# A change to a kernel

A Trainium2 kernel in raw Bass. Each change is traced through the code before it is run; then its result is given, and at the end why.

## The inputs

From the reference program:

~~~python
kernel_name = 'mk_dlrm_tower_d1_rec_r8_51d1a9'
~~~

The reference program's inputs, by name, type and shape:

~~~text
dense_ctx: float32 [512, 16]
ids: int32 [512, 8]
tbl_0: float32 [1250, 1024]
tbl_1: float32 [1250, 1024]
tbl_2: float32 [1250, 1024]
tbl_3: float32 [1250, 1024]
tbl_4: float32 [12500, 1024]
tbl_5: float32 [1250, 1024]
tbl_6: float32 [1250, 1024]
tbl_7: float32 [1250, 1024]
W_top1: float32 [1040, 512]
b_top1: float32 [512]
W_top2: float32 [512, 256]
b_top2: float32 [256]
W_top3: float32 [256, 1]
L0_rec_Wn1: float32 [1024, 1024]
L0_rec_bn1: float32 [1024]
L0_rec_Wn2: float32 [1024, 1024]
L0_rec_bn2: float32 [1024]
L0_rec_Wa1: float32 [2048, 1024]
L0_rec_ba1: float32 [1024]
L0_rec_Wa2: float32 [1024, 1024]
L0_rec_ba2: float32 [1024]
L0_rec_Wo1: float32 [2048, 1024]
L0_rec_bo1: float32 [1024]
L0_rec_Wo2: float32 [1024, 1024]
L0_rec_bo2: float32 [1024]
L0_rec_not_idx: int32 [2]
L0_rec_and_pairs: int32 [2, 2]
L0_rec_or_pairs: int32 [1, 2]
~~~

## The kernel

This version passes the check below. Parts that the changes do not touch are left out, as marked.

~~~python
from contextlib import ExitStack
import concourse.bass as bass
from concourse import mybir
ALU = mybir.AluOpType
ACT = mybir.ActivationFunctionType
AX = mybir.AxisListType
F32 = mybir.dt.float32
F32R = mybir.dt.float32r
I32 = mybir.dt.int32
P = 128
B = 512
H = 1024
KT = H // P
BT = B // P
NF = 8
# ... lines 16 to 26 stand in the diff
U_N1, U_REST, U_SLOT = 8, 16, 24
# ... lines 28 to 43 stand in the diff
        used = [base]
        def place(name, shape, dt, at=None):
            size = 4
            for n in shape[1:]:
                size *= n
            if at is None:
                at = used[0]
                used[0] += (size + 31) // 32 * 32
            return nc.alloc_sbuf_tensor_at(name, shape, dt, offset=at)
        SPLIT = 2 * KT * B * 4
        area = [used[0] + i * SPLIT for i in range(4)]
        used[0] += 4 * SPLIT
        at_a, at_b, at_c, at_d = area
        xs = [place("x0_split", [P, 2, KT, B], F32R, at_a), place("x1_split", [P, 2, KT, B], F32R, at_b)]
        us = [place("u0_split", [P, 2, KT, B], F32R, at_c), place("u1_split", [P, 2, KT, B], F32R, at_d)]
        not_out = place("not_out", [P, 2, KT, B], F32, at_a)
        slot_split = [place("slot_even", [P, 2, KT, B], F32R, at_b), place("slot_odd", [P, 2, KT, B], F32R, at_c)]
        or_split = place("or_split", [P, 2, KT, B], F32R, at_a)
        and_split = place("and_split", [P, 2, KT, B], F32R, at_b)
        z_split = place("z_split", [P, 2, KT, B], F32R, at_c)
        rows1 = place("rows_input1", [P, BT, H], F32, at_d)
        partial = place("partial", [P, KT, B], F32, at_d)
        and_sum = place("and_sum", [P, KT, B], F32, at_d + SPLIT // 2)
        h1_split = place("h1_split", [P, 2, D1 // P, B], F32R, at_d)
        h2 = place("h2", [P, D2 // P, B], F32, at_d + SPLIT // 2)
        y = place("y", [1, B], F32, at_d + SPLIT // 2 + D2 // P * B * 4)
        at_rows = used[0]
# ... lines 71 to 79 stand in the diff
        vec = place("vec", [P, NV], F32)
        z_bias = place("z_bias", [P, KT], F32)
        ids_sb = place("ids_sb", [P, BT, NF], I32)
        fields_i = place("fields_i", [P, NSLOT], I32)
        fields_f = place("fields_f", [P, NSLOT], F32)
        field_no = place("field_no", [P, NF], F32)
# ... lines 86 to 100 stand in the diff
        w_row = place("w_row", [P, NF], F32)
        rest_row = place("rest_row", [P, BT, NF], F32)
        rest_idx = place("rest_idx", [P, BT, NF], I32)
        w_not = place("w_not", [P, 2, NF], F32)
        w_t = place("w_t", [P, 2], F32)
        not_same = place("not_same", [P, 1], F32)
# ... lines 107 to 109 left out
        acc = [ctx.enter_context(nc.psum_tensor(f"acc{i}", [P, B], F32)) for i in range(MB)]
        tps = [ctx.enter_context(nc.psum_tensor(f"tps{i}", [P, BT, P], F32)) for i in range(TB)]
        def sem(name):
            return ctx.enter_context(nc.semaphore(name))
        ids_in = sem("ids_in")
        vec_in = sem("vec_in")
        dense_in = sem("dense_in")
        raw_in = [sem(f"raw_in{i}") for i in range(RR)]
        w_hi = sem("w_hi")
        w_lo = sem("w_lo")
# ... lines 120 to 139 stand in the diff
        or_hi = sem("or_hi")
# ... lines 141 to 151 stand in the diff
            sp.dma_start(ids_sb[:], ids.rearrange("(t p) f -> p t f", p=P)).then_inc(ids_in, 16)
            sp.dma_start(fields_i[:], fields.partition_broadcast(P)).then_inc(ids_in, 16)
            def load(chunk, c, r, first=False):
                if not first:
                    sp.wait_ge(w_lo, c - 1)
# ... lines 157 to 162 stand in the diff
                    load(i * 2 + r, i * 2 + r, r)
            with sp.Fori(16, 40) as i:
                for r in range(RR):
                    load(i * 2 + (r - 16), i * 2 + r, r)
            for c in range(80, N_CHUNK):
                load(c - 16, c, c % RR)
            sp.wait_ge(y_set, 1)
            sp.dma_start(out.rearrange("b o -> o b"), y[:]).then_inc(stored, 16)
            sp.wait_ge(stored, 16)
        @block.gpsimd
        def _(pool):
            for f in range(NF):
                pool.memset(offs[:, f:f + 1], float(offsets[f]))
                pool.memset(field_no[:, f:f + 1], float(f))
            pool.memset(ident[:], 0.0).then_inc(consts_set, 1)
            pool.wait_ge(consts_set, 1)
            pool.affine_select(out=ident[:], in_=ident[:], compare_op=ALU.not_equal, fill=1.0, base=0,
                               pattern=[[-1, P]], channel_multiplier=1).then_inc(consts_set, 1)
            def gather(dst, src, idx, landed):
                pool.indirect_dma_start(dst, None, src, bass.IndirectOffsetOnAxis(ap=idx, axis=0),
                                        bounds_check=src.shape[0] - 1, oob_is_err=False).then_inc(landed, 16)
# ... lines 184 to 192 stand in the diff
                r = n % REST_RING
                if n >= REST_RING:
                    pool.wait_ge(rest_summed, n - REST_RING + 1)
                gather(rest_ring[:, r, :], table, rest_idx[:, n // NF, n % NF:n % NF + 1], rest_in[r])
# ... lines 197 to 225 stand in the diff
                for n in ns:
                    if n >= TB:
                        pe.wait_ge(tr_free[n % TB], n // TB)
                    for t in range(BT):
                        src = rows[:, n // 4, t, n % 4 * P:(n % 4 + 1) * P] if n < KT else rows1[:, t, (n - KT) * P:(n - KT + 1) * P]
                        ins = pe.transpose(tps[n % TB][:, t, :], src, ident[:])
                    ins.then_inc(tr_done, 1)
            def rest_units(t):
                pe.wait_ge(rest_summed, NF * (t + 1))
                for q in range(2):
# ... lines 236 to 244 stand in the diff
                if k == 2:
                    pe.wait_ge(rows_in[1], 64)
                    input_units(range(4, 8))
                if k == 6:
                    pe.wait_ge(rows1_in, 64)
                    input_units(range(8, 12))
                pe.wait_ge(tr_free[k % TB], k // TB + 1)
                for g in range(2):
                    if k == 0:
                        pe.wait_ge(w_lo, g + 1)
                    ins = product(g, g, xs[0], k, k, k == 0, k == KT - 1)
                    if k == KT - 1:
                        ins.then_inc(mm_done, 1)
            input_units(range(12, 16))
            for g in range(2, 16):
                f, c = g % 4 // 2, g % 8 // 4 * 2 + g % 2
                if g in REST_TR:
                    rest_units(REST_TR.index(g))
                pe.wait_ge(w_lo, g // 8 * 4 + c + 1)
                if g >= MB:
                    pe.wait_ge(acc_free[g % MB], g // MB)
                for k in range(KT):
                    if g == 2:
                        pe.wait_ge(tr_free[k % TB], (KT + k) // TB + 1)
                    ins = product(g % MB, c, xs[f], k, k, k == 0, k == KT - 1)
                ins.then_inc(mm_done, 1)
            for g in range(16):
# ... lines 272 to 302 stand in the diff
                    for part, x in enumerate((and_split, or_split)):
                        w = 2 * u + part
                        pe.wait_ge(w_lo, hh * 8 + (C_L2 + w + 1))
                        for k in range(KT):
                            if part == 0 and k == 0:
                                pe.wait_ge(and_lo, KT)
                            if part == 1 and k in (0, KT - 1):
                                pe.wait_ge(acc_free[2 + k // (KT - 1)], S_L2 // MB)
                            ins = product(u, w % 4, x, k, k, part + k == 0, part == 1 and k == KT - 1)
                    ins.then_inc(mm_done, 1)
            for j in range(D1 // P):
                pe.wait_ge(w_lo, C_T1 + j + 1)
                pe.wait_ge(acc_free[j], (S_T1 + j) // 4)
                pe.wait_ge(acc_free[2], S_T1 // MB)
                for k in range(KT - 1):
                    product(j, j, z_split, k, k, k == 0, False)
            pe.wait_ge(dense_lo, 1)
# ... lines 320 to 329 stand in the diff
                pe.wait_ge(acc_free[k], S_T2 // MB)
                if k == 0:
                    pe.wait_ge(acc_free[1], S_T2 // MB)
                for j in range(D2 // P):
                    ins = product(j, C_T2 % WR, h1_split, k, j * K2 + k, k == 0, k == K2 - 1)
                    if k == K2 - 1:
                        ins.then_inc(mm_done, 1)
            pe.wait_ge(vec_in, 16)
            pe.wait_ge(acc_free[2], (S_T3) // 4)
            for k in range(D2 // P):
                pe.wait_ge(acc_free[k], S_T2 // MB + 1)
                ins = pe.matmul(acc[2][0:1, :], vec[:, V_W3 + k:V_W3 + k + 1], h2[:, k, :], start=k == 0, stop=k == D2 // P - 1)
            ins.then_inc(mm_done, 1)
        @block.scalar
        def _(act):
            def weights_hi(r, rw, landed, steps=None):
                act.wait_ge(raw_in[rw], landed)
                if steps is not None:
                    act.wait_ge(mm_done, steps)
                act.copy(w_split[:, r, 0, :], w_raw[:, rw, :]).then_inc(w_hi, 1)
            def chunk_hi(c, steps=None):
                weights_hi(c % WR, c % RR, 16 * (c // RR + 1), steps)
            def slot_chunk_hi(s, h):
                weights_hi((h + 3) % WR, (h + 3) % RR, s * 64 + 16 * ((C_PAIR + h + 3) // RR + 1),
# ... lines 354 to 359 stand in the diff
                act.wait_ge(tr_done, n + 1)
                operand_hi(xs[n // KT], n % KT)
                if n == KT - 1:
                    chunk_hi(2)
                    chunk_hi(3)
            act.wait_ge(vec_in, 16)
            def move_rest(t):
                for q in range(2):
                    n = U_REST + 2 * t + q
                    act.wait_ge(tr_done, n + 1)
                    act.copy(z_add[:, 4 * q:4 * q + 4, t * P:(t + 1) * P], tps[n % TB][:]).then_inc(tr_free[n % TB], 1)
            for g in range(16):
# ... lines 372 to 377 left out
                act.wait_ge(mm_done, g + 1)
                bias = vec[:, V_N1 + j:V_N1 + j + 1]
                act.activation(us[f][:, 0, j, :], acc[g % MB][:], ACT.Relu, bias=bias)
                act.activation(acc[g % MB][:], acc[g % MB][:], ACT.Relu, bias=bias).then_inc(hid_hi, 1)
            for g in range(16):
                u, f, j = g % 8, g % 4 // 2, g // 4 * 2 + g % 2
                if u in SPLIT_AT:
                    c = KT + g // 8 * 4 + SPLIT_AT[u]
                    chunk_hi(c, steps_of_not_chunk(c - WR))
                if S_N2 + g in REST_TR:
                    move_rest(REST_TR.index(S_N2 + g))
                act.wait_ge(mm_done, S_N2 + g + 1)
# ... lines 390 to 403 stand in the diff
            for i in range(2):
# ... lines 405 to 412 stand in the diff
            first_operand(4, V_O1)
            act.wait_ge(mm_done, S_PAIR + 5 * KT)
            act.wait_ge(acc_free[MB - 1], (S_PAIR + 4 * KT) // MB)
            for h in range(KT):
                if h < KT - 1:
                    slot_chunk_hi(5, h)
                act.copy(and_split[:, 0, h, :], and_sum[:, h, :]).then_inc(and_hi, 1)
                act.wait_ge(pair_in, 2 * KT + h + 1)
                act.activation(or_split[:, 0, h, :], acc[h % MB][:], ACT.Relu).then_inc(or_hi, 1)
            for j in range(KT):
                for c in (C_L2 + 2 + 2 * j, C_L2 + 3 + 2 * j):
# ... lines 424 to 430 stand in the diff
                chunk_hi(c, S_T1)
            chunk_hi(C_T2, S_T1 + 1)
            for j in range(D1 // P):
                act.wait_ge(mm_done, S_T1 + j + 1)
                bias = vec[:, V_T1 + j:V_T1 + j + 1]
                act.activation(h1_split[:, 0, j, :], acc[j][:], ACT.Relu, bias=bias)
                act.activation(acc[j][:], acc[j][:], ACT.Relu, bias=bias).then_inc(h1_hi, 1)
            for j in range(D2 // P):
                act.wait_ge(mm_done, S_T2 + j + 1)
                act.activation(h2[:, j, :], acc[j][:], ACT.Relu,
                               bias=vec[:, V_T2 + j:V_T2 + j + 1]).then_inc(acc_free[j], 1)
        @block.vector
        def _(dve):
            links = [0]
            def link(ins):
                links[0] += 1
                ins.then_inc(prep, 1)
                dve.wait_ge(prep, links[0])
            def cols(ap, n, *shape):
                return ap.broadcast_to([P, *shape]) if n is None else ap
            dve.wait_ge(consts_set, 1)
            dve.wait_ge(ids_in, 32)
            dve.tensor_copy(fields_f[:], fields_i[:])
# ... lines 454 to 466 stand in the diff
                                  ALU.subtract).then_inc(w_lo, 1)
            def chunk_lo(c):
                lo_of_weights(c % WR, c % RR, c + 1)
            def slot_chunk_lo(s, h):
                lo_of_weights((h + 3) % WR, (h + 3) % RR, s * KT + (C_PAIR + h + 4))
            for c in range(2):
                chunk_lo(c)
            dve.tensor_reduce(paired[:], onehot[:, 2:NSLOT, :].rearrange("p s f -> p f s"), AX.X, ALU.max)
            link(dve.tensor_tensor(notted[:], onehot[:, 0, :], onehot[:, 1, :], ALU.max))
            link(dve.tensor_scalar(remain[:], paired[:], -1.0, 1.0, ALU.mult, ALU.add))
            link(dve.tensor_tensor(w_row[:], remain[:], notted[:], ALU.is_gt))
            link(dve.tensor_scalar(rest_row[:].rearrange("p t f -> p f t"),
                                   w_row[:].unsqueeze(2).broadcast_to([P, NF, BT]), -float(V), float(V), ALU.mult, ALU.add))
            dve.tensor_tensor(rest_idx[:], rest_row[:], row_no[:], ALU.add).then_inc(idx_set, 1)
            def operand_lo(dst, h, made):
                bank = tps[h % TB][:].rearrange("p t b -> p (t b)")
                dve.wait_ge(op_hi, made)
                dve.tensor_tensor(dst[:, 1, h, :], bank, dst[:, 0, h, :].bitcast(F32), ALU.subtract)\
                    .then_inc(tr_free[h % TB], 1)
            for n in range(2 * KT):
                operand_lo(xs[n // KT], n % KT, n + 1)
# ... lines 488 to 503 stand in the diff
            link(dve.tensor_reduce(w_t[:], w_not[:], AX.X, ALU.add))
            dve.tensor_scalar(w_t[:, 1:2], w_t[:, 1:2], not_same[:, 0:1], None, ALU.mult)
            link(dve.tensor_scalar(n_rest[:], n_rest[:], float(NPAIR), None, ALU.add))
            link(dve.reciprocal(inv_count[:], n_rest[:]))
            dve.wait_ge(vec_in, 16)
# ... lines 509 to 584 stand in the diff
                        dve.wait_ge(pair_in, KT + h + 1)
# ... lines 586 to 594 stand in the diff
                dve.wait_ge(and_hi, h + 1)
                dve.tensor_tensor(and_split[:, 1, h, :], and_sum[:, h, :], and_split[:, 0, h, :].bitcast(F32),
                                  ALU.subtract).then_inc(and_lo, 1)
                dve.wait_ge(t_added, 2 * KT)
                dve.tensor_scalar(z_add[:, h, :], z_add[:, h, :], inv_count[:, 0:1], z_bias[:, h:h + 1],
                                  ALU.mult, ALU.add).then_inc(z_fin, 1)
                add_partial(5, h)
                dve.wait_ge(or_hi, h + 1)
                dve.scalar_tensor_tensor(out=or_split[:, 1, h, :], in0=acc[h % MB][:], scalar=0.0,
                                         in1=or_split[:, 0, h, :].bitcast(F32), op0=ALU.max, op1=ALU.subtract)\
                    .then_inc(acc_free[h % MB], 1)
            for j in range(KT):
                for c in (C_L2 + 2 + 2 * j, C_L2 + 3 + 2 * j):
# ... lines 608 to 615 stand in the diff
                                         in1=z_add[:, j, :], op0=ALU.mult, op1=ALU.add).then_inc(z_in, 1)
                dve.wait_ge(z_hi, j + 1)
                dve.tensor_tensor(z_split[:, 1, j, :], acc[j % MB][:], z_split[:, 0, j, :].bitcast(F32),
                                  ALU.subtract).then_inc(acc_free[j % MB], 1)
            for c in (C_T1 + 2, C_T1 + 3, C_T2):
                chunk_lo(c)
            for j in range(D1 // P):
                dve.wait_ge(h1_hi, j + 1)
                dve.tensor_tensor(h1_split[:, 1, j, :], acc[j][:], h1_split[:, 0, j, :].bitcast(F32),
                                  ALU.subtract).then_inc(acc_free[j], 1)
            dve.wait_ge(mm_done, S_T3 + 1)
            dve.tensor_copy(y[:], acc[2][0:1, :]).then_inc(y_set, 1)
def kernel(**inputs):
    import numpy as np
    import concourse.bacc as bacc
    from concourse.bass_utils import run_bass_kernel_spmd
    def chunked(w):
        k, n = w.shape
# ... lines 634 to 655 stand in the diff
    arrays = {n: np.ascontiguousarray(v) for n, v in arrays.items()}
    args = [nc.dram_tensor(n, v.shape, mybir.dt.from_np(v.dtype), kind="ExternalInput").ap() for n, v in arrays.items()]
    out = nc.dram_tensor("out", (B, 1), F32, kind="ExternalOutput").ap()
    program(nc, *args, out, offsets)
    return run_bass_kernel_spmd(nc, [arrays], core_ids=[0]).results[0]["out"]
~~~

## The check

Each version is built for the chip and then run in the instruction-level simulator with its race detector on. The run must end, and the outputs must be finite and agree with the reference within bounds. A version can fail by a data race, a semaphore race, a deadlock, NaN or inf, wrong values, a read of memory that it has not written, or a refusal by the build. The simulator fills memory that was never written with NaN and refuses most reads of bytes that still belong to an earlier tile.

## Change 1, to the kernel above

~~~diff
--- before.py
+++ after.py
@@ -16,11 +16,17 @@
 NSLOT = 8
 NPAIR = 3
 HALF = H // 2
+NQ = 4
+QUAD = P // NQ
+QW = H // NQ
+NG = B // QUAD
+GU = NG // KT
 MB, TB = 4, 4
 WR = 4
 RR = 2
 D1, D2 = 512, 256
 KD = 16
+WARM_UP = 34
 S_N1, S_N2, S_PAIR, S_L2, S_T1, S_T2, S_T3 = 0, 16, 32, 80, 88, 92, 94
 C_PAIR, C_L2, C_T1, C_T2 = 16, 64, 80, 84
 N_CHUNK = 85
@@ -28,16 +34,21 @@
 V_N1, V_N2, V_A1, V_A2, V_O1, V_O2, V_T1, V_T2, V_W3 = 0, 8, 16, 24, 32, 40, 48, 52, 54
 NV = 56
 SPLIT_AT = {0: 3, 3: 4, 4: 5, 7: 6}
-A0_AT = (4, 5, 6, 7, 10, 11, 14, 15)
-REST_AT = (0, 3, 3, 2)
+A0_AT = (6, 7, 8, 9, 10, 11, 14, 15)
+REST_AT = (3, 0, 2, 3)
+REST_TR = (6, 10, 14, 18)
 REST_RING = 3
-REST_TR = (5, 9, 13, 17)
+REST_STEPS, _n = {}, 0
+for _g in range(2, 17):
+    REST_STEPS[_g] = range(_n, _n + REST_AT[_g % 4])
+    _n += REST_AT[_g % 4]
 def steps_of_not_chunk(c):
     layer, j = divmod(c, KT)
     return 16 * layer + j // 2 * 4 + j % 2 + 3
 def program(nc, table, ids, fields, chunks, vectors, dense, w_dense, out, offsets):
     V = table.shape[0]
     chunk_rows = chunks.rearrange("c p n -> (c p) n")
+    quarter_rows = table.rearrange("v (q c) -> (v q) c", q=NQ)
     half_rows = table.rearrange("v (g c) -> (v g) c", g=2)
     with ExitStack() as ctx:
         base = (nc.sbuf_base + 63) // 64 * 64
@@ -71,9 +82,11 @@
         rows = place("rows", [P, 2, BT, HALF], F32)
         rest_ring = place("rest_ring", [P, REST_RING, H], F32, at_rows)
         rest_acc = place("rest_acc", [P, H], F32, at_rows + REST_RING * H * 4)
+        slot_rows = place("slot_rows", [P, NG, KT, QUAD], F32, at_rows)
         dense_raw = place("dense_raw", [KD, B + D1], F32, at_rows)
-        dense_split = place("dense_split", [KD, 2, B + D1], F32R, at_rows + (B + D1) * 4)
+        dense_split = place("dense_split", [3 * QUAD, B + D1], F32R, at_rows + (B + D1) * 4)
         z_add = place("z_add", [P, KT, B], F32)
+        rest_sum = z_add[:, :, B - P:]
         w_raw = place("w_raw", [P, RR, KT * P], F32)
         w_split = place("w_split", [P, WR, 2, KT * P], F32R)
         ident = place("ident", [P, P], F32)
@@ -86,15 +99,21 @@
         offs = place("offs", [P, NF], F32)
         row_no = place("row_no", [P, BT, NF], F32)
         onehot = place("onehot", [P, NSLOT, NF], F32)
-        picked = place("picked", [P, NSLOT, BT, NF], F32)
-        slot_row = place("slot_row", [P, NSLOT, BT], F32)
+        picked = place("picked", [P, 2, BT, NF], F32)
+        in_row = place("in_row", [P, 2, BT], F32)
+        row0_idx = place("row0_idx", [P, 2, BT], I32)
         row1_idx = place("row1_idx", [P, BT], I32)
-        slot_idx = place("slot_idx", [P, NSLOT, 2, BT], I32)
+        ids_q = place("ids_q", [P, NG, NF], I32)
+        row_q = place("row_q", [P, NG, NF], F32)
+        picked_q = place("picked_q", [P, 2 * NPAIR, NG, NF], F32, at_d + SPLIT // 2)
+        slot_row = place("slot_row", [P, 2 * NPAIR, NG], F32)
+        slot_idx = place("slot_idx", [P, 2 * NPAIR, NG], I32)
+        past_end = place("past_end", [P, 1], F32)
         is_t0 = place("is_t0", [P, NSLOT], F32)
         is_t1 = place("is_t1", [P, NSLOT], F32)
-        skip = place("skip", [P, NSLOT], F32)
-        masks = place("masks", [P, NSLOT * 2], I32)
-        mask_now = place("mask_now", [P, 2], I32)
+        which_t = place("which_t", [P, NSLOT], I32)
+        w_sel = place("w_sel", [P, NSLOT], F32)
+        w_emb = place("w_emb", [P, NSLOT], F32)
         paired = place("paired", [P, NF], F32)
         notted = place("notted", [P, NF], F32)
         remain = place("remain", [P, NF], F32)
@@ -120,20 +139,21 @@
         consts_set = sem("consts_set")
         prep = sem("prep")
         idx_set = sem("idx_set")
+        quads_in = sem("quads_in")
         rows_in = [sem(f"rows_in{g}") for g in range(2)]
+        slot_in = [sem(f"slot_in{n}") for n in range(KT)]
+        tp_done = sem("tp_done")
+        selected = sem("selected")
         rows1_in = sem("rows1_in")
         rest_in = [sem(f"rest_in{r}") for r in range(REST_RING)]
         rest_summed = sem("rest_summed")
         tr_done = sem("tr_done")
         tr_free = [sem(f"tr_free{i}") for i in range(TB)]
-        picked0 = sem("picked0")
-        picked1 = sem("picked1")
         op_hi = sem("op_hi")
         mm_done = sem("mm_done")
         acc_free = [sem(f"acc_free{i}") for i in range(MB)]
         hid_hi = sem("hid_hi")
         t_added = sem("t_added")
-        mask_set = sem("mask_set")
         pair_in = sem("pair_in")
         and_hi = sem("and_hi")
         and_lo = sem("and_lo")
@@ -141,11 +161,18 @@
         z_fin = sem("z_fin")
         z_in = sem("z_in")
         z_hi = sem("z_hi")
+        dense_zero = sem("dense_zero")
         dense_hi = sem("dense_hi")
         dense_lo = sem("dense_lo")
         h1_hi = sem("h1_hi")
         y_set = sem("y_set")
         stored = sem("stored")
+        def unit_of(s, h, part):
+            if s == 0:
+                return slot_split[0][:, part, h, :], tps[h % TB][:].rearrange("p t b -> p (t b)")
+            w = GU * QUAD
+            bank = tps[h % TB][:].rearrange("p t b -> p (t b)").rearrange("p (k b) -> p k b", k=KT)
+            return slot_split[s % 2][:, part, :, h * w:(h + 1) * w], bank
         block = ctx.enter_context(nc.Block())
         @block.sync
         def _(sp):
@@ -157,6 +184,8 @@
                 sp.dma_start(w_raw[:, r, :], chunk_rows[bass.ds(chunk * P, P), :]).then_inc(raw_in[r], 16)
             load(0, 0, 0, first=True)
             load(1, 1, 1, first=True)
+            for q in range(NQ):
+                sp.dma_start(ids_q[q * QUAD:(q + 1) * QUAD], ids.rearrange("(g r) f -> r g f", r=QUAD)).then_inc(quads_in, 16)
             sp.dma_start(vec[:], vectors).then_inc(vec_in, 16)
             with sp.Fori(1, 16) as i:
                 for r in range(RR):
@@ -184,9 +213,12 @@
             pool.wait_ge(idx_set, 1)
             for g in range(2):
                 for t in range(BT):
-                    gather(rows[:, g, t, :], half_rows, slot_idx[:, 0, g, t:t + 1], rows_in[g])
+                    gather(rows[:, g, t, :], half_rows, row0_idx[:, g, t:t + 1], rows_in[g])
             for t in range(BT):
                 gather(rows1[:, t, :], table, row1_idx[:, t:t + 1], rows1_in)
+            for q in range(NQ):
+                pool.wait_ge(consts_set, 2 + q)
+                pool.memset(past_end[q * QUAD:(q + 1) * QUAD, :], float(NQ * (V - 1) + q)).then_inc(consts_set, 1)
             pool.wait_ge(idx_set, 2)
             pool.wait_ge(tr_done, KT)
             for n in range(BT * NF):
@@ -197,29 +229,23 @@
             pool.wait_ge(idx_set, 3)
             pool.wait_ge(tr_done, U_SLOT)
             for s in range(2 * NPAIR):
-                for g in range(2):
-                    if s >= 1:
-                        pool.wait_ge(tr_done, U_SLOT + (s - 1) * KT + 4 * (g + 1))
-                    for t in range(BT):
-                        gather(rows[:, g, t, :], half_rows, slot_idx[:, 2 + s, g, t:t + 1], rows_in[g])
-            pool.wait_ge(tr_done, U_SLOT + 6 * KT)
+                for n in range(KT):
+                    if s == 1:
+                        pool.wait_ge(tp_done, KT)
+                    elif s > 1:
+                        pool.wait_ge(tp_done, (s - 1) * KT + n + 1)
+                    for g in range(GU * n, GU * (n + 1)):
+                        gather(slot_rows[:, g].rearrange("p k c -> p (k c)"), quarter_rows,
+                               slot_idx[:, s, g:g + 1], slot_in[n])
+            pool.wait_ge(tp_done, 2 * NPAIR * KT)
+            pool.memset(dense_split[:].bitcast(F32), 0.0).then_inc(dense_zero, 1)
             pool.dma_start(dense_raw[:, 0:B], dense).then_inc(dense_in, 16)
             pool.dma_start(dense_raw[:, B:B + D1], w_dense).then_inc(dense_in, 16)
         @block.tensor
         def _(pe):
-            def unit(src, bank, h):
-                for t in range(BT):
-                    c = h % 4 * P
-                    ins = pe.transpose(tps[bank][:, t, :], src[:, h // 4, t, c:c + P], ident[:])
-                ins.then_inc(tr_done, 1)
-            def slot_unit(s, h, bank):
-                if bank == 0:
-                    pe.wait_ge(rows_in[h // 4], s * 64 + 128)
-                pe.wait_ge(tr_free[bank], s * 2 + (U_SLOT + h) // 4)
-                unit(rows, bank, h)
             def product(bank, w, x, k, wk, start, stop):
                 lhs = [w_split[:, w, p, wk * P:(wk + 1) * P] for p in range(2)]
-                for n, (a, b) in enumerate(((0, 0), (1, 0), (0, 1))):
+                for n, (a, b) in enumerate(((0, 0), (0, 1), (1, 0))):
                     ins = pe.matmul(acc[bank][:], lhs[a], x[:, b, k, :], start=start and n == 0, stop=stop and n == 2)
                 return ins
             def input_units(ns):
@@ -236,9 +262,13 @@
                     n = U_REST + 2 * t + q
                     pe.wait_ge(tr_free[n % TB], n // TB)
                     for h in range(4):
-                        ins = pe.transpose(tps[n % TB][:, h, :], rest_acc[:, (4 * q + h) * P:(4 * q + h + 1) * P], ident[:])
+                        k = 4 * q + h
+                        ins = pe.transpose(tps[n % TB][:, h, :], rest_sum[:, k, :], ident[:])
                     ins.then_inc(tr_done, 1)
             pe.wait_ge(consts_set, 2)
+            pe.wait_ge(w_hi, 1)
+            for _ in range(WARM_UP):
+                pe.transpose(tps[TB - 1][:, 0, :], ident[:], ident[:])
             pe.wait_ge(rows_in[0], 64)
             input_units(range(0, 4))
             for k in range(KT):
@@ -272,31 +302,31 @@
                 u, f, c = g % 8, g % 4 // 2, g % 8 // 4 * 2 + g % 2
                 if S_N2 + g in REST_TR:
                     rest_units(REST_TR.index(S_N2 + g))
-                if g in A0_AT:
-                    slot_unit(0, A0_AT.index(g), A0_AT.index(g) % TB)
                 pe.wait_ge(acc_free[1 + 2 * f], 4)
                 pe.wait_ge(w_lo, KT + g // 8 * 4 + c + 1)
                 pe.wait_ge(acc_free[u % MB], (S_N2 + g) // MB)
                 for k in range(KT):
                     ins = product(u % MB, c, us[f], k, k, k == 0, k == KT - 1)
                 ins.then_inc(mm_done, 1)
-            def slot_steps(s, par, build):
+            def slot_steps(s, par):
                 for h in range(KT):
-                    if build:
-                        slot_unit(s + 1, h, h % 4)
                     pe.wait_ge(w_lo, s * KT + (C_PAIR + h + 1))
-                    pe.wait_ge(acc_free[h % 4], s * 2 + (S_PAIR + h) // 4)
+                    pe.wait_ge(acc_free[h % MB], s * 2 + (S_PAIR + h) // MB)
                     for k in range(KT):
-                        if h == 0 and k in (0, 6, 7):
-                            n = U_SLOT + max(k, 5)
-                            pe.wait_ge(tr_free[n % TB], s * 2 + (n // TB + 1))
-                        ins = product(h % 4, h % 4, slot_split[par], k, k, k == 0, k == KT - 1)
+                        if h == 0 and isinstance(s, int) and s == 0:
+                            if k >= 5:
+                                pe.wait_ge(tr_free[k % TB], (U_SLOT + k) // TB + 1)
+                            elif k == 0:
+                                pe.wait_ge(tr_free[0], (U_SLOT + 4) // TB + 1)
+                        elif h == 0 and k == 0:
+                            pe.wait_ge(tr_free[TB - 1], s * 2 + ((U_SLOT + KT - 1) // TB + 1))
+                        ins = product(h % MB, h % WR, slot_split[par], k, k, k == 0, k == KT - 1)
                     ins.then_inc(mm_done, 1)
-            with pe.Fori(0, 2) as i:
-                slot_steps(i * 2, 0, True)
-                slot_steps(i * 2 + 1, 1, True)
-            slot_steps(4, 0, True)
-            slot_steps(5, 1, False)
+            slot_steps(0, 0)
+            slot_steps(1, 1)
+            with pe.Fori(1, NPAIR) as i:
+                slot_steps(i * 2, 0)
+                slot_steps(i * 2 + 1, 1)
             with pe.Fori(0, 2) as hh:
                 for u in range(4):
                     pe.wait_ge(acc_free[u], hh + S_L2 // 4)
@@ -320,10 +350,8 @@
             pe.wait_ge(acc_free[3], S_T1 // MB)
             for j in range(D1 // P):
                 product(j, j, z_split, KT - 1, KT - 1, False, False)
-                for n, (a, b) in enumerate(((0, 0), (1, 0), (0, 1))):
-                    ins = pe.matmul(acc[j][:], dense_split[:, a, B + j * P:B + (j + 1) * P], dense_split[:, b, 0:B],
-                                    start=False, stop=n == 2)
-                ins.then_inc(mm_done, 1)
+                pe.matmul(acc[j][:], dense_split[:, B + j * P:B + (j + 1) * P], dense_split[:, 0:B],
+                          start=False, stop=True).then_inc(mm_done, 1)
             K2 = D1 // P
             pe.wait_ge(w_lo, C_T2 + 1)
             for k in range(K2):
@@ -354,6 +382,10 @@
                            s * KT + (S_PAIR + h))
             def operand_hi(dst, h):
                 act.copy(dst[:, 0, h, :], tps[h % TB][:].rearrange("p t b -> p (t b)")).then_inc(op_hi, 1)
+            def slot_operand_hi(s, h):
+                act.wait_ge(selected, s * KT + h + 1)
+                dst, bank = unit_of(s, h, 0)
+                act.copy(dst, bank).then_inc(op_hi, 1)
             for c in range(2):
                 chunk_hi(c)
             for n in range(2 * KT):
@@ -390,14 +422,11 @@
                 act.activation(not_out[:, f, j, :], acc[g % MB][:], ACT.Tanh,
                                bias=vec[:, V_N2 + j:V_N2 + j + 1]).then_inc(acc_free[g % MB], 1)
                 if g in A0_AT:
-                    h = A0_AT.index(g)
-                    act.wait_ge(picked1, h + 1)
-                    operand_hi(slot_split[0], h)
+                    slot_operand_hi(0, A0_AT.index(g))
             def first_operand(s, bias_at):
                 for h in range(KT):
                     slot_chunk_hi(s, h)
-                    act.wait_ge(picked1, s * KT + (KT + h + 1))
-                    operand_hi(slot_split[1], h)
+                    slot_operand_hi(s + 1, h)
                     act.wait_ge(mm_done, s * KT + (S_PAIR + h + 1))
                     act.activation(partial[:, h, :], acc[h % MB][:], ACT.Identity,
                                    bias=vec[:, bias_at + h:bias_at + h + 1]).then_inc(acc_free[h % MB], 1)
@@ -405,8 +434,7 @@
                 first_operand(i * 2, V_A1)
                 for h in range(KT):
                     slot_chunk_hi(i * 2 + 1, h)
-                    act.wait_ge(picked1, i * (2 * KT) + (2 * KT + h + 1))
-                    operand_hi(slot_split[0], h)
+                    slot_operand_hi(i * 2 + 2, h)
                     if i == 0:
                         act.wait_ge(pair_in, h + 1)
                         act.activation(and_sum[:, h, :], acc[h % MB][:], ACT.Relu).then_inc(acc_free[h % MB], 1)
@@ -424,7 +452,10 @@
                     chunk_hi(c, S_L2 + j)
                 if j == 4:
                     act.wait_ge(dense_in, 32)
-                    act.copy(dense_split[:, 0, :], dense_raw[:]).then_inc(dense_hi, 1)
+                    act.wait_ge(dense_zero, 1)
+                    act.copy(dense_split[0:KD, :], dense_raw[:])
+                    act.copy(dense_split[QUAD:QUAD + KD, 0:B], dense_raw[:, 0:B])
+                    act.copy(dense_split[2 * QUAD:2 * QUAD + KD, B:], dense_raw[:, B:]).then_inc(dense_hi, 1)
                 act.wait_ge(z_in, j + 1)
                 act.copy(z_split[:, 0, j, :], acc[j % MB][:]).then_inc(z_hi, 1)
             for c in (C_T1 + 2, C_T1 + 3):
@@ -454,13 +485,12 @@
             link(dve.tensor_tensor(row_no[:], ids_sb[:], offs[:].unsqueeze(1).broadcast_to([P, BT, NF]), ALU.add))
             link(dve.tensor_tensor(onehot[:], fields_f[:].unsqueeze(2).broadcast_to([P, NSLOT, NF]),
                                    field_no[:].unsqueeze(1).broadcast_to([P, NSLOT, NF]), ALU.is_equal))
-            first = slice(0, 2)
-            link(dve.tensor_tensor(picked[:, first], onehot[:, first].unsqueeze(2).broadcast_to([P, 2, BT, NF]),
+            link(dve.tensor_tensor(picked[:], onehot[:, 0:2].unsqueeze(2).broadcast_to([P, 2, BT, NF]),
                                    row_no[:].unsqueeze(1).broadcast_to([P, 2, BT, NF]), ALU.mult))
-            link(dve.tensor_reduce(slot_row[:, first], picked[:, first], AX.X, ALU.add))
-            dve.tensor_scalar(slot_idx[:, 0, 0, :], slot_row[:, 0, :], 2.0, None, ALU.mult)
-            dve.tensor_scalar(slot_idx[:, 0, 1, :], slot_row[:, 0, :], 2.0, 1.0, ALU.mult, ALU.add)
-            dve.tensor_copy(row1_idx[:], slot_row[:, 1, :]).then_inc(idx_set, 1)
+            link(dve.tensor_reduce(in_row[:], picked[:], AX.X, ALU.add))
+            dve.tensor_scalar(row0_idx[:, 0, :], in_row[:, 0, :], 2.0, None, ALU.mult)
+            dve.tensor_scalar(row0_idx[:, 1, :], in_row[:, 0, :], 2.0, 1.0, ALU.mult, ALU.add)
+            dve.tensor_copy(row1_idx[:], in_row[:, 1, :]).then_inc(idx_set, 1)
             def lo_of_weights(r, rw, made):
                 dve.wait_ge(w_hi, made)
                 dve.tensor_tensor(w_split[:, r, 1, :], w_raw[:, rw, :], w_split[:, r, 0, :].bitcast(F32),
@@ -488,16 +518,21 @@
                 if n == KT - 1:
                     chunk_lo(2)
                     chunk_lo(3)
+            pairs = (P, 2 * NPAIR, NG)
+            dve.wait_ge(quads_in, 16 * NQ)
+            link(dve.tensor_tensor(row_q[:], ids_q[:], offs[:].unsqueeze(1).broadcast_to([P, NG, NF]), ALU.add))
+            link(dve.tensor_tensor(picked_q[:], onehot[:, 2:].unsqueeze(2).broadcast_to([*pairs, NF]),
+                                   row_q[:].unsqueeze(1).broadcast_to([*pairs, NF]), ALU.mult))
+            dve.tensor_reduce(slot_row[:], picked_q[:], AX.X, ALU.add)
             dve.tensor_scalar(is_t0[:], fields_f[:], fields_f[:, 0:1], None, ALU.is_equal)
             dve.tensor_scalar(is_t1[:], fields_f[:], fields_f[:, 1:2], None, ALU.is_equal)
-            link(dve.tensor_tensor(picked[:], onehot[:].unsqueeze(2).broadcast_to([P, NSLOT, BT, NF]),
-                                   row_no[:].unsqueeze(1).broadcast_to([P, NSLOT, BT, NF]), ALU.mult))
-            dve.tensor_reduce(slot_row[:], picked[:], AX.X, ALU.add)
-            link(dve.tensor_tensor(skip[:], is_t0[:], is_t1[:], ALU.max))
-            link(dve.scalar_tensor_tensor(out=slot_row[:], in0=skip[:].unsqueeze(2).broadcast_to([P, NSLOT, BT]),
-                                          scalar=float(V), in1=slot_row[:], op0=ALU.mult, op1=ALU.add))
-            dve.tensor_scalar(slot_idx[:, 2:, 0, :], slot_row[:, 2:], 2.0, None, ALU.mult)
-            dve.tensor_scalar(slot_idx[:, 2:, 1, :], slot_row[:, 2:], 2.0, 1.0, ALU.mult, ALU.add).then_inc(idx_set, 1)
+            link(dve.tensor_scalar(which_t[:], fields_f[:], fields_f[:, 1:2], None, ALU.is_equal))
+            link(dve.tensor_tensor(w_sel[:], is_t0[:], is_t1[:], ALU.max))
+            link(dve.tensor_scalar(w_emb[:], w_sel[:], -1.0, 1.0, ALU.mult, ALU.add))
+            dve.wait_ge(consts_set, 2 + NQ)
+            link(dve.scalar_tensor_tensor(out=slot_row[:], in0=slot_row[:], scalar=float(1 - V),
+                                          in1=w_emb[:, 2:].unsqueeze(2).broadcast_to(pairs), op0=ALU.add, op1=ALU.mult))
+            dve.tensor_scalar(slot_idx[:], slot_row[:], float(NQ), past_end[:, 0:1], ALU.mult, ALU.add).then_inc(idx_set, 1)
             dve.tensor_reduce(n_rest[:], remain[:], AX.X, ALU.add)
             dve.tensor_scalar(not_same[:], is_t0[:, 1:2], -1.0, 1.0, ALU.mult, ALU.add)
             link(dve.tensor_tensor(w_not[:], onehot[:, 0:2, :], remain[:].unsqueeze(1).broadcast_to([P, 2, NF]), ALU.mult))
@@ -509,76 +544,103 @@
             link(dve.scalar_tensor_tensor(out=z_bias[:], in0=vec[:, V_A2:V_A2 + KT], scalar=2.0,
                                           in1=vec[:, V_O2:V_O2 + KT], op0=ALU.mult, op1=ALU.add))
             link(dve.tensor_scalar(z_bias[:], z_bias[:], inv_count[:, 0:1], None, ALU.mult))
-            dve.tensor_copy(masks[:].rearrange("p (s m) -> p s m", m=2)[:, :, 0], is_t0[:])
-            link(dve.tensor_copy(masks[:].rearrange("p (s m) -> p s m", m=2)[:, :, 1], is_t1[:]))
-            n = 0
+            def rest_sums(g):
+                for n in REST_STEPS.get(g, ()):
+                    t, fld = divmod(n, NF)
+                    row, w = rest_ring[:, n % REST_RING, :], w_row[:, fld:fld + 1]
+                    dve.wait_ge(rest_in[n % REST_RING], 16 * (n // REST_RING + 1))
+                    if n > 0:
+                        dve.wait_ge(rest_summed, n)
+                    if fld == 0:
+                        ins = dve.tensor_scalar(rest_acc[:], row, w, None, ALU.mult)
+                    elif fld < NF - 1:
+                        ins = dve.scalar_tensor_tensor(out=rest_acc[:], in0=row, scalar=w, in1=rest_acc[:],
+                                                       op0=ALU.mult, op1=ALU.add)
+                    else:
+                        if t >= 1:
+                            dve.wait_ge(tr_done, U_REST + 2 * t)
+                        for q in range(NQ):
+                            part = slice(q * QW, (q + 1) * QW)
+                            ins = dve.scalar_tensor_tensor(
+                                out=rest_sum[:, :, q * QUAD:(q + 1) * QUAD],
+                                in0=row[:, part].rearrange("p (k c) -> p k c", k=KT), scalar=w,
+                                in1=rest_acc[:, part].rearrange("p (k c) -> p k c", k=KT), op0=ALU.mult, op1=ALU.add)
+                    ins.then_inc(rest_summed, 1)
             for g in range(16):
                 u, f, j = g % 8, g % 4 // 2, g // 4 * 2 + g % 2
                 if u in SPLIT_AT and g > 0:
                     chunk_lo(g // 8 * 4 + SPLIT_AT[u])
-                for _ in range(REST_AT[g % 4]):
-                    t, fld = divmod(n, NF)
-                    row, w = rest_ring[:, n % REST_RING, :], w_row[:, fld:fld + 1]
-                    dve.wait_ge(rest_in[n % REST_RING], 16 * (n // REST_RING + 1))
-                    if fld == 0:
-                        if t >= 1:
-                            dve.wait_ge(tr_done, U_REST + 2 * t)
-                        ins = dve.tensor_scalar(rest_acc[:], row, w, None, ALU.mult)
-                    else:
-                        dve.wait_ge(rest_summed, n)
-                        ins = dve.scalar_tensor_tensor(out=rest_acc[:], in0=row, scalar=w, in1=rest_acc[:],
-                                                       op0=ALU.mult, op1=ALU.add)
-                    ins.then_inc(rest_summed, 1)
-                    n += 1
+                rest_sums(g)
                 dve.wait_ge(hid_hi, g + 1)
                 dve.tensor_tensor(us[f][:, 1, j, :], acc[g % MB][:], us[f][:, 0, j, :].bitcast(F32), ALU.subtract)\
                     .then_inc(acc_free[g % MB], 1)
-            def pick(m, h, so_far):
-                bank = tps[h % TB][:].rearrange("p t b -> p (t b)")
-                dve.copy_predicated(bank, mask_now[:, m:m + 1].broadcast_to([P, B]), not_out[:, m, h, :])\
-                    .then_inc((picked0, picked1)[m], 1)
-                if m == 0:
-                    dve.wait_ge(picked0, so_far)
-            def set_masks(s):
-                dve.tensor_copy(mask_now[:], masks[:, 2 * s + 4:2 * s + 6]).then_inc(mask_set, 1)
-                dve.wait_ge(mask_set, s + 1)
-            set_masks(0)
+            def transpose(s, h):
+                if s == 0:
+                    if h == 0:
+                        for n in range(KT):
+                            dve.wait_ge(slot_in[n], 16 * GU)
+                    src, dst = slot_rows[:, :, h, :], tps[h % TB][:].rearrange("p t b -> p (t b)")
+                    dst = dst.rearrange("p (g r) -> p g r", g=NG)
+                else:
+                    dve.wait_ge(slot_in[h], 16 * GU * (s + 1))
+                    src = slot_rows[:, h * GU:(h + 1) * GU]
+                    dst = tps[h % TB][:].rearrange("p t b -> p (t b)").rearrange("p (k g r) -> p g k r", k=KT, g=GU)
+                dve.transpose(dst, src).then_inc(tp_done, 1)
+            def select(s, h, which):
+                dve.wait_ge(tp_done, s * KT + h + 1)
+                bank = unit_of(s, h, 0)[1]
+                blocks = not_out[:].rearrange("p m k b -> p (m k) b")
+                if s == 0:
+                    bank, result = bank.unsqueeze(1), blocks[:, bass.ds(which * KT + h, 1), :]
+                else:
+                    result = blocks[:, bass.ds(which * KT, KT), h * GU * QUAD:(h + 1) * GU * QUAD]
+                dve.scalar_tensor_tensor(out=bank, in0=result, scalar=w_sel[:, 2 + s:3 + s], in1=bank,
+                                         op0=ALU.mult, op1=ALU.add).then_inc(selected, 1)
+            def slot_operand_lo(s, h):
+                dve.wait_ge(op_hi, 2 * KT + s * KT + h + 1)
+                hi, bank = unit_of(s, h, 0)
+                dve.tensor_tensor(unit_of(s, h, 1)[0], bank, hi.bitcast(F32), ALU.subtract).then_inc(tr_free[h % TB], 1)
+            def which_result(s):
+                return dve.value_load(which_t[0:1, 2 + s:3 + s], min_val=0, max_val=1)
+            which = which_result(0)
             for g in range(16):
                 if g % 8 in SPLIT_AT:
                     chunk_lo(KT + g // 8 * 4 + SPLIT_AT[g % 8])
+                rest_sums(S_N2 + g)
                 if g in A0_AT:
                     h = A0_AT.index(g)
-                    dve.wait_ge(tr_done, U_SLOT + h + 1)
+                    if h == 0:
+                        dve.wait_ge(tr_free[TB - 1], U_SLOT // TB)
+                    transpose(0, h)
                     last = S_N2 + h // 2 * 4 + 2 + h % 2
                     dve.wait_ge(acc_free[last % MB], last // MB + 1)
-                    pick(0, h, h + 1)
-                    pick(1, h, h + 1)
-                    operand_lo(slot_split[0], h, 2 * KT + h + 1)
+                    select(0, h, which)
+                    slot_operand_lo(0, h)
             def add_not_result(f, j):
-                if j == 0:
-                    dve.wait_ge(tr_free[TB - 1], U_SLOT // TB)
-                    if f == 1:
-                        dve.wait_ge(t_added, KT)
+                if j == 0 and f == 1:
+                    dve.wait_ge(t_added, KT)
                 dve.scalar_tensor_tensor(out=z_add[:, j, :], in0=not_out[:, f, j, :], scalar=w_t[:, f:f + 1],
                                          in1=z_add[:, j, :], op0=ALU.mult, op1=ALU.add).then_inc(t_added, 1)
-            def build(s, dst, h):
-                dve.wait_ge(tr_done, s * KT + (U_SLOT + h + 1))
-                pick(0, h, s * KT + (h + 1))
-                pick(1, h, None)
+            def build(s, h, which):
+                if h == 0:
+                    transpose(s, 0)
                 slot_chunk_lo(s - 1, h)
-                operand_lo(dst, h, s * KT + (2 * KT + h + 1))
+                select(s, h, which)
+                if h < KT - 1:
+                    transpose(s, h + 1)
+                slot_operand_lo(s, h)
             def add_partial(s, h):
                 dve.wait_ge(mm_done, s * KT + (S_PAIR + h + 1))
                 dve.wait_ge(acc_free[h % MB], s * 2 + ((S_PAIR - KT + h) // MB + 1))
                 dve.tensor_tensor(acc[h % MB][:], acc[h % MB][:], partial[:, h, :], ALU.add).then_inc(pair_in, 1)
             for i in range(2):
-                set_masks(i * 2 + 1)
+                which = which_result(i * 2 + 1)
                 for h in range(KT):
-                    build(i * 2 + 1, slot_split[1], h)
+                    build(i * 2 + 1, h, which)
                     add_not_result(i, h)
-                set_masks(i * 2 + 2)
+                which = which_result(i * 2 + 2)
                 for h in range(KT):
-                    build(i * 2 + 2, slot_split[0], h)
+                    build(i * 2 + 2, h, which)
                     add_partial(i * 2 + 1, h)
                     if i == 1:
                         dve.wait_ge(acc_free[h % MB], (S_PAIR + KT + h) // MB + 1)
@@ -586,9 +648,9 @@
                         dve.scalar_tensor_tensor(out=and_sum[:, h, :], in0=acc[h % MB][:], scalar=0.0,
                                                  in1=and_sum[:, h, :], op0=ALU.max, op1=ALU.add)\
                             .then_inc(acc_free[h % MB], 1)
-            set_masks(5)
+            which = which_result(5)
             for h in range(KT):
-                build(5, slot_split[1], h)
+                build(5, h, which)
             for h in range(KT):
                 if h < KT - 1:
                     slot_chunk_lo(5, h)
@@ -608,8 +670,10 @@
                     chunk_lo(c)
                 if j == 4:
                     dve.wait_ge(dense_hi, 1)
-                    dve.tensor_tensor(dense_split[:, 1, :], dense_raw[:], dense_split[:, 0, :].bitcast(F32),
-                                      ALU.subtract).then_inc(dense_lo, 1)
+                    hi = dense_split[0:KD, :].bitcast(F32)
+                    dve.tensor_tensor(dense_split[2 * QUAD:2 * QUAD + KD, 0:B], dense_raw[:, 0:B], hi[:, 0:B], ALU.subtract)
+                    dve.tensor_tensor(dense_split[QUAD:QUAD + KD, B:], dense_raw[:, B:], hi[:, B:], ALU.subtract)\
+                        .then_inc(dense_lo, 1)
                 dve.wait_ge(z_fin, j + 1)
                 dve.wait_ge(mm_done, S_L2 + j + 1)
                 dve.scalar_tensor_tensor(out=acc[j % MB][:], in0=acc[j % MB][:], scalar=inv_count[:, 0:1],
@@ -634,22 +698,30 @@
         return w.reshape(k // P, P, n // P, P).transpose(2, 1, 0, 3).reshape(n // P, P, k)
     def columns(v):
         return v.reshape(-1, P).T
+    def embedding_order(w, axis=0):
+        shape = list(w.shape)
+        w = w.reshape(shape[:axis] + [NQ, KT, QUAD] + shape[axis + 1:]).swapaxes(axis, axis + 1)
+        return w.reshape(shape)
     a = {n: np.asarray(v) for n, v in inputs.items()}
     tables = [a[f"tbl_{f}"] for f in range(NF)]
     sizes = [t.shape[0] for t in tables]
     offsets = [sum(sizes[:f]) for f in range(NF)]
     r = {n: a["L0_rec_" + n] for n in ("Wn1", "bn1", "Wn2", "bn2", "Wa1", "ba1", "Wa2", "ba2", "Wo1", "bo1", "Wo2", "bo2")}
+    for n in ("Wn2", "Wa2", "Wo2"):
+        r[n] = embedding_order(r[n], 1)
+    for n in ("bn2", "ba2", "bo2"):
+        r[n] = embedding_order(r[n])
     second = np.stack([chunked(r["Wa2"]), chunked(r["Wo2"])], axis=1).reshape(2 * KT, P, H)
     top2 = chunked(a["W_top2"])
     chunks = np.concatenate([
         chunked(r["Wn1"]), chunked(r["Wn2"]),
-        chunked(r["Wa1"][:H]), chunked(r["Wa1"][H:]), chunked(r["Wo1"][:H]), chunked(r["Wo1"][H:]),
-        second, chunked(a["W_top1"][:H]), top2.transpose(1, 0, 2).reshape(1, P, H)])
+        *(chunked(embedding_order(w)) for w in (r["Wa1"][:H], r["Wa1"][H:], r["Wo1"][:H], r["Wo1"][H:])),
+        second, chunked(embedding_order(a["W_top1"][:H])), top2.transpose(1, 0, 2).reshape(1, P, H)])
     vectors = np.concatenate([columns(v) for v in (
         r["bn1"], r["bn2"], r["ba1"], r["ba2"], r["bo1"], r["bo2"], a["b_top1"], a["b_top2"], a["W_top3"][:, 0])], axis=1)
     fields = np.concatenate([a["L0_rec_not_idx"], a["L0_rec_and_pairs"].reshape(-1), a["L0_rec_or_pairs"].reshape(-1)])
     arrays = {
-        "table": np.concatenate(tables), "ids": a["ids"], "fields": fields, "chunks": chunks, "vectors": vectors,
+        "table": np.concatenate([*tables, np.zeros((1, H), tables[0].dtype)]), "ids": a["ids"], "fields": fields, "chunks": chunks, "vectors": vectors,
         "dense": a["dense_ctx"].T, "w_dense": a["W_top1"][H:],
     }
     nc = bacc.Bacc("TRN2", target_bir_lowering=False, num_devices=1)
~~~

### Trace

1. The diff, in order.
- Constants: `NQ=4`, `QUAD=32`, `QW=256`, `NG=16`, `GU=2`, `WARM_UP=34`; new `A0_AT`, `REST_AT`, `REST_TR`, and the dictionary `REST_STEPS`.
- `quarter_rows` view of the table.
- SBUF: `slot_rows` over `rows`; `dense_split` becomes 96 partitions; `rest_sum` lies inside `z_add`; `picked_q` lies in area d; small tiles change.
- Semaphores: `quads_in`, `slot_in`, `tp_done`, `selected`, `dense_zero` added; `picked0/1` and `mask_set` removed.
- SP: four `ids_q` loads. Pool: `past_end`, quarter gathers, memset of `dense_split`.
- PE: slot transposes removed, warm-up added, `product` order changed, slot waits changed, one dense matmul.
- ACT: `slot_operand_hi`, three dense copies.
- DVE: index arithmetic, rest sums, `dve.transpose` into `tps`, `select` with a loaded register, new operand order.
- Host: `embedding_order`, one zero row on the table.

2. Space. The four areas are 131072 bytes, `rows` 16384, `z_add` 16384, `w_raw` 8192, `w_split` 32768: 204800. Printed small tiles: 1408 (`ident` to `onehot`), 2336 (`picked` to `w_emb`), 96, 416 and about 64. The total is about 209120 plus `base`. The Trainium skill (SBUF page) gives about 208 KiB usable, 212992 bytes. The change adds 2240 and removes 1536, a net 704, leaving about 3870 less `base`. `base` is not printed, so a little doubt stays; the visible sum fits.

3. Overlays. `slot_rows` is 16*8*32*4 = 16384, exactly `rows`. `picked_q` is 3072 bytes at `at_d + 16384`, past `rows1` (16384 bytes). Its next writer is DVE itself, `us[1][:, 1, ...]`, after the reduce and several `link` waits. Closed.

4. Indices. Does a substituted slot read stale rows? `(row + 1 - V) * w_emb`, times 4, plus `4(V-1)+q` gives `4*row+q` for weight 1 and `4(V-1)+q` for weight 0. The second is a quarter of the appended zero row, inside `4V-1`. Every gather lands. `past_end` is set in four quadrants, each after `wait_ge(consts_set, 2 + q)`, so the count reaches 6, and DVE waits for 6. `ids_q` has four DMAs, 64 = `16 * NQ`. The rest index still exceeds the bound for weight 0, since `V` includes the new row.

5. Layout. Partition `q*32+r` of `slot_rows[g,k,c]` holds sample `g*32+r`, feature `q*256+k*32+c`. The Trainium skill (VectorE page) says the transpose works on independent 32×32 blocks, so chunk k, partition `q*32+c`, column `g*32+r` results. `embedding_order` puts feature `q*256+k*32+c` at `k*128+q*32+c`. It matches. For `s>0`, unit h takes g=2h and 2h+1 to `(k g r)`, and `unit_of` stores 64 columns of every k. Both sides agree. Outputs of Wn2, Wa2, Wo2 with their biases, and inputs of Wa1, Wo1, W_top1, are permuted; hidden layers are not. Output to PSUM is four-byte, as the PSUM rules want.

6. Rest sums. Counts at g=2,3,4 are 2,3,3, which make 8; then 6,7,8 make 16; 10,11,12 make 24; 14,15,16 make 32. `REST_TR` 6, 10, 14, 18 needs 8, 16, 24, 32. DVE reaches n=7 at g=4, before PE group 6 stops for it. n=31 runs at `rest_sums(16)`, before PE step 18. No cycle.

7. Is `rest_sum` overwritten while PE reads it? For t=1 DVE waits `tr_done >= 18`, which is both units of t=0. For t=3, ACT writes `z_add[:, 0:4, 384:512]` after unit 22, while unit 23 reads k=4..7. These are disjoint. ACT moves of t=0..2 touch columns below 384. The last-field write order `q*QUAD` equals step 5's order, so z is consistent. A fresh `rest_acc` at fld 0 waits `rest_summed >= n`, its last reader.

8. Pool gathers. s=0 waits `tr_done >= 24`, which implies `rest_summed` 32, so ring and accumulator are dead. s=1 waits `tp_done >= 8`. s=2, n=0 waits 9, n=7 waits 16; s=5, n=7 waits 40. Each is the transpose that read those g. `slot_in[n]` rises 32 per s, and DVE waits `32*(s+1)`; the next pair is issued only after that. The dense memset waits 48.

9. `tps` banks. Before `transpose(0,0)`, `wait_ge(tr_free[3], 6)` covers unit 23 (23//4+1 = 6), and ACT moves in order, so all four banks are free. The same wait replaces the removed one before `add_not_result`. In `build`, `transpose(s,h+1)` writes bank (h+1)%4 while ACT may read bank h%4: distinct banks. The bank's former user is unit h-3; its ACT read was awaited by `slot_operand_lo(s,h-3)`, and `select(s,h)` waited on `transpose(h)`, issued after that operation. Closed.

10. `select`. Reads after `tp_done >= s*8+h+1`. For s=0, h=4 at g=10, `last` = 26, and ACT increments `acc_free[2]` before it waits on `selected`. No cycle. h=7 waits step 31, so later s may read all blocks. `which_t` was linked before `value_load`; value 1 wins when both fields match, like the removed second pick. One PSUM input only. With weight 0, a finite tanh times zero adds nothing.

11. PE slot waits. s=0: k=0 wants `tr_free[0] >= 8` (unit 4), k=5,6,7 want 8. s=1 wants `tr_free[3] >= 10`, and 6+2+2 = 10. s=5 wants 18, matching 6+12. Loop `Fori(1, 3)` covers s=2..5.

12. Reuse of `slot_split`. s=2 into buffer 0: ACT has waited `mm_done` 40. s=3 into buffer 1: ACT waited `pair_in` 8, which follows `mm_done` 48. s=4: ACT waited 56. s=5: does ACT wait for step 3 of pairs? It waits `selected >= 41`, issued after DVE `add_partial(3,7)`, which waits `mm_done` 64. Closed.

13. Circular wait? DVE build(1,0): `slot_chunk_lo(0,0)` needs ACT's `slot_chunk_hi(0,0)` (needs `mm_done` 32), then select, then ACT's copy, then `op_hi`. ACT next wants `mm_done` 33, from PE with `w_lo` 17, whose chunk 16 was split in N2. PE s=1 wants unit (1,7), which both reach. Middle trip s=3 and last s=5 repeat this.

14. Dense part. Memset after 48 transposes, `dense_zero`, then three ACT copies after `dense_in` 32, DVE residuals after `dense_hi`. Rows 0-15 give hi·hi, 32-47 x hi·w lo, 64-79 x lo·w hi; the rest are zeros. Start partitions 0, 32, 64 are legal. The zeros are written as F32 under an F32R name; zero has the same bits, and the Trainium skill does not say whether a build check objects.

15. Warm-up writes `tps[3]` from `ident` after `consts_set` 2; unit 3 later overwrites it on PE before anyone reads. The `product` reorder keeps all waits ahead of the three matmuls.

16. Weighing. No fault was found. The riskiest new access is the DVE transpose into a `tps` bank that ACT and DVE used; `wait_ge(op_hi, 2 * KT + s * KT + h + 1)` and the `tp_done` waits close it. Remaining doubt is a builder rule on the multi-dimensional transpose, the F32-written F32R zeros, and the unseen `base`. The forecast is a pass.

Verdict before the run: it passes the check (chance of passing: 80 in 100).

### Result

The version passed the check.

## Why change 1 passed

A near version failed with a data race:

~~~text
RaceCondition: Serialization hazard (Pool instruction with Q7 core 2 writing SBUF partitions 32-47 then Pool instruction with Q7 core 0 writing SBUF partitions 32-47): the earlier instruction is Pool instruction #20 and engine Pool is only synchronized with Pool instructions through #4 when the current instruction issues; two Q7 cores both reading, or both writing, the same 16 SBUF partitions at the same time can corrupt data and hang the Pool engine (seen on trn2 hardware). Make the Pool engine wait for the earlier instruction's completion before it issues the current one.
Earlier instruction:
[cut]
~~~

From that version to this one:

~~~diff
--- before.py
+++ after.py
@@ -204,6 +204,4 @@
                 pool.memset(offs[:, f:f + 1], float(offsets[f]))
                 pool.memset(field_no[:, f:f + 1], float(f))
-            for q in range(NQ):
-                pool.memset(past_end[q * QUAD:(q + 1) * QUAD, :], float(NQ * (V - 1) + q))
             pool.memset(ident[:], 0.0).then_inc(consts_set, 1)
             pool.wait_ge(consts_set, 1)
@@ -219,4 +217,7 @@
             for t in range(BT):
                 gather(rows1[:, t, :], table, row1_idx[:, t:t + 1], rows1_in)
+            for q in range(NQ):
+                pool.wait_ge(consts_set, 2 + q)
+                pool.memset(past_end[q * QUAD:(q + 1) * QUAD, :], float(NQ * (V - 1) + q)).then_inc(consts_set, 1)
             pool.wait_ge(idx_set, 2)
             pool.wait_ge(tr_done, KT)
@@ -529,4 +530,5 @@
             link(dve.tensor_tensor(w_sel[:], is_t0[:], is_t1[:], ALU.max))
             link(dve.tensor_scalar(w_emb[:], w_sel[:], -1.0, 1.0, ALU.mult, ALU.add))
+            dve.wait_ge(consts_set, 2 + NQ)
             link(dve.scalar_tensor_tensor(out=slot_row[:], in0=slot_row[:], scalar=float(1 - V),
                                           in1=w_emb[:, 2:].unsqueeze(2).broadcast_to(pairs), op0=ALU.add, op1=ALU.mult))
~~~

The place most likely to break is the `past_end` memsets. They start at partitions 0, 32, 64 and 96, and the settled rule counts Q7 cores from an operand's start partition. Core 0 therefore serves partitions 32-47 at q=1, while in a full-width memset core 2 serves them.

The near version issued these four right after sixteen full-width memsets of `offs` and `field_no`, with no wait. The message names core 2, then core 0, both writing 32-47, with Pool synchronized only through #4. Sixteen memsets after #4 end at #20, so the pair is likely the last `field_no` memset and the q=1 memset. The message states that two Q7 cores both writing the same 16 SBUF partitions at the same time can corrupt data and hang the Pool engine, and that rule decides the near case. The Trainium skill (GPSIMD page) adds that consecutive Pool instructions are no barrier between cores.

Here `pool.wait_ge(consts_set, 2 + q)` stands before each memset. At q=0 it waits for `affine_select`, which itself followed a wait on the full-width `ident` memset. At q=1, 2 and 3 it waits for the preceding quadrant. The later `dense_split` memset covers partitions 0-95; quadrants 0 to 2 were waited for by then, and q=3 wrote 96-127. Because the writes now come later, `dve.wait_ge(consts_set, 2 + NQ)`, which is 6, guards the reader of `past_end`. The memory behaviour on a chip was not run.

The trace in hindsight. Step 4 decides it: it quotes `wait_ge(consts_set, 2 + q)` and counts to 6, and its count is right. It uses the wait only to show that `past_end` is written before DVE reads it. The hazard between Q7 cores on partitions 32-47 is never raised, and step 16 ranks the transpose into a `tps` bank as riskiest instead. Steps 2, 14 and 16 left doubts about the unseen `base`, the F32-written zeros in `dense_split`, and a build rule on the multi-dimensional transpose; the pass settles all three for build and simulator. Step 2 rested on that unprinted `base`.

To carry over. When Pool compute instructions with different start partitions touch the same SBUF partitions, map each one's cores from its own start, and look for a wait on the earlier one's completion before the later one issues. If the writes move later, check that the reader's wait count moves too.
